# A change to a kernel

A Trainium2 kernel in raw Bass. Each change is traced through the code before it is run; then its result is given, and at the end why.

## The inputs

The reference program's inputs, by name, type and shape:

~~~text
x: float32 [32, 32, 512]
ctx_768: float32 [32, 257, 384]
mask_BxS2_bf1: bool [32, 257]
L0_xattn_Wq: float32 [512, 512]
L0_xattn_Wk: float32 [384, 512]
L0_xattn_Wv: float32 [384, 512]
L0_xattn_Wo: float32 [512, 512]
L0_attn_Wq: float32 [512, 512]
L0_attn_Wk: float32 [512, 512]
L0_attn_Wv: float32 [512, 512]
L0_attn_Wo: float32 [512, 512]
L0_attn_bo: float32 [512]
L0_ffn_n1_w: float32 [512]
L0_ffn_qkv_w: float32 [1536, 512]
L0_ffn_o_w: float32 [512, 512]
L0_ffn_n2_w: float32 [512]
L0_ffn_gate_w: float32 [8, 512]
L0_ffn_up_w: float32 [2048, 512]
L0_ffn_down_w: float32 [512, 2048]
~~~

## The kernel

This version passes the check below. Parts that the changes do not touch are left out, as marked.

~~~python
from contextlib import ExitStack
import concourse.bass as bass
from concourse import mybir
F32 = mybir.dt.float32
F32R = mybir.dt.float32r
U8 = mybir.dt.uint8
ALU = mybir.AluOpType
ACT = mybir.ActivationFunctionType
AX = mybir.AxisListType
P = 128
D = 512
KC = D // P
CC = 3
HD = 32
SEQ = 32
NB = 32
KEYS = 257
MAIN = KEYS - 1
PAIRS = NB // 2
TILES = NB * SEQ // P
HALVES = 2
HT = TILES // HALVES
HALF = HT * P
# ... lines 24 to 31 left out
CREDIT = 1
# ... lines 33 to 39 left out
USE_UP = (36, 44)
USES = 52 // 2
FREES = 36 // 2
class Chain:
    def __init__(self, eng, sem):
        self.eng, self.sem, self.base, self.n = eng, sem, 0, 0
    def step(self, ins):
        ins.then_inc(self.sem, 1)
        self.n += 1
# ... lines 49 to 51 left out
        self.before, self.per = self.base + self.n, per
# ... lines 53 to 59 left out
def stand_alone(eng, passed):
    eng.sem_inc(passed, 1)
def product(pe, out, left, right, first, last):
    pe.matmul(out, left[0], right[0], start=first, stop=False)
    pe.matmul(out, left[0], right[1], start=False, stop=False)
    return pe.matmul(out, left[1], right[0], start=False, stop=last)
class Shared:
    def __init__(self, nc, stack):
        self.raw = stack.enter_context(nc.sbuf_tensor("raw", [P, KC, D], F32))
        self.heads_raw = stack.enter_context(nc.sbuf_tensor("heads_raw", [P, KC, HALF], F32R))
# ... lines 70 to 75 stand in the diff
        self.gate_step = stack.enter_context(nc.semaphore("gate_step"))
        self.causal_step = stack.enter_context(nc.semaphore("causal_step"))
        self.unit_in = [stack.enter_context(nc.semaphore(f"unit_in{i}")) for i in range(2)]
        self.heads_in = stack.enter_context(nc.semaphore("c_heads_in"))
def load_heads(sp, shared, heads_dram, h):
    sp.dma_start(shared.heads_raw[:].bitcast(F32).rearrange("p t d -> p (t d)").rearrange("p (q n) -> p q n", q=HPAIRS),
                 heads_dram.rearrange("(h q) p n -> h p q n", h=HALVES)[bass.ds(h, 1)]
                 .rearrange("o p q n -> (o p) q n")).then_inc(shared.heads_in, 16)
def build(nc, x, ctx_main, ctx_last, mask, wq, wk, wv, units, gate, n1, n2, bo, out):
    heads_dram = nc.dram_tensor("heads_scratch", (PAIRS, P, 256), F32, kind="Internal").ap()
    vlast_dram = nc.dram_tensor("vlast_scratch", (NB, 4, P), F32, kind="Internal").ap()
    with ExitStack() as stack:
        banks = {}
        for name in ("proj0", "proj1", "tr0", "tr1", "s0", "s1", "o0", "o1"):
            banks[name] = stack.enter_context(nc.psum_tensor(name, [P, 512], F32))
        ident = stack.enter_context(nc.sbuf_tensor("ident", [P, P], F32))
        shared = Shared(nc, stack)
# ... lines 93 to 95 left out
def cross_attention(nc, banks, ident, shared, x, ctx_main, ctx_last, mask, wq, wk, wv,
# ... lines 97 to 99 left out
    with ExitStack() as stack:
        def sb(name, shape, dt=F32):
            return stack.enter_context(nc.sbuf_tensor(name, shape, dt))
        def sem(name):
            return stack.enter_context(nc.semaphore(name))
        def split_pair(name, shape):
            return sb(name + "_hi", shape, F32R), sb(name + "_lo", shape, F32R)
        proj = [banks["proj0"], banks["proj1"]]
        tr = [banks["tr0"], banks["tr1"]]
        score_bank = [banks["s0"], banks["s1"], *tr]
        out_bank = [banks["o0"], banks["o1"]]
        wv_raw, wq_raw = sb("wv_raw", [P, CC, D]), shared.raw
        wk_s, wv_s, wq_s = split_pair("wk", [P, CC, D]), split_pair("wv", [P, CC, D]), split_pair("wq", [P, KC, D])
# ... lines 113 to 118 left out
        ctx_s = [split_pair(f"ctx{i}", [P, CC, 512]) for i in range(2)]
# ... lines 120 to 123 left out
        probs = sb("probs", [P, 2, KC, KEYS])
        v_last = probs[0:NB, 0, :, 0:P]
        probs_t = sb("probs_t", [P, 2, 2, KC, P])
        x_raw = sb("x_raw", [P, D])
# ... lines 128 to 134 stand in the diff
        rstd = sb("rstd", [P, 1])
        minus_half = sb("minus_half", [P, 1])
# ... lines 137 to 143 left out
        passed_pool, passed_dve, passed_sp = sem("passed_pool"), sem("passed_dve"), sem("passed_sp")
# ... lines 145 to 159 left out
        k_done = [sem(f"k_done{i}") for i in range(2)]
        v_full = [sem(f"v_full{i}") for i in range(2)]
        v_done = [sem(f"v_done{i}") for i in range(2)]
        s_full, s_read = sem("s_full"), sem("s_read")
        bias_ready, exp_done = sem("bias_ready"), sem("exp_done")
        pt_full = [sem(f"pt_full{i}") for i in range(2)]
        pt_done = [sem(f"pt_done{i}") for i in range(2)]
# ... lines 167 to 170 left out
        def _(sp):
# ... lines 172 to 203 left out
            sp.dma_start(shared.gate_raw[:], gate).then_inc(shared.const_in, 16)
            for row, vector in zip(shared.rows, (n1, n2, bo)):
                sp.dma_start(row[:], vector.unsqueeze(0).to_broadcast([P, D])).then_inc(shared.const_in, 16)
            sp.wait_ge(w_lo, 4)
            for v in range(2):
                sp.dma_start(shared.raw[:, 2 * v:2 * v + 2, :], units[0, :, 2 * v:2 * v + 2, :]
                             ).then_inc(shared.unit_in[v], 16)
# ... lines 211 to 223 left out
            for par in range(2):
                sp.wait_ge(heads_out[par], 16 * TILES // HALVES + CREDIT)
# ... lines 226 to 229 left out
        def _(pool):
            chain = Chain(pool, pool_step)
            pool.sem_inc(v_full[1], CREDIT)
            def split_ctx(t, par):
                q = 2 * t + par
                wait(pool, s_read, 8 * q - 8 + KC)
# ... lines 236 to 239 left out
                wait(pool, v_full[1], 2 * q - 2 + CREDIT)
# ... lines 241 to 262 left out
            pool.memset(q_diag[:], 0.0).then_inc(diag_zero, 1)
            for part in gate_s:
                pool.memset(part[:].bitcast(F32), 0.0).then_inc(gate_step, 1)
            pool.memset(shared.causal[:], 0.0).then_inc(shared.causal_step, 1)
            pool.wait_ge(shared.causal_step, 1)
            for b in range(4):
                rows = slice(32 * b, 32 * b + 32)
                pool.affine_select(out=shared.causal[rows, :], in_=shared.causal[rows, :], compare_op=ALU.is_ge,
                                   fill=-BIG, base=0, pattern=[[-1, SEQ]], channel_multiplier=1
                                   ).then_inc(shared.causal_step, 1)
                pool.wait_ge(shared.causal_step, b + 2)
# ... lines 274 to 282 left out
        def _(act):
            def copy_k(t, par, j):
                q = 2 * t + par
                act.wait_ge(k_full[0], 2 * q + j + 1)
                act.activation(k_t[par][:, 2 * j, :, 0:MAIN],
                               proj[0][:].rearrange("p (b n) -> p b n", b=2), ACT.Copy).then_inc(k_done[0], 1)
            def copy_v(t, par, j):
                q = 2 * t + par
                act.wait_ge(v_full[0], 2 * q + j + 1)
                act.activation(v_sb[par][:, j, 0, :], proj[0][:], ACT.Copy).then_inc(v_done[0], 1)
            def exps(t, par, b):
# ... lines 294 to 299 left out
                last.then_inc(exp_done, 1)
            def copy_pt(t, par, b):
                q = 2 * t + par
                act.wait_ge(pt_full[0], 2 * q + b + 1)
                act.activation(probs_t[:, b, 0].rearrange("p g n -> p (g n)"), tr[0][:], ACT.Copy
                               ).then_inc(pt_done[0], 1)
            def copy_xt(t):
                act.wait_ge(xt_full, t + 1)
                act.activation(x_t[0][:].rearrange("p c n -> p (c n)"), tr[0][:], ACT.Copy).then_inc(xt_hi, 1)
# ... lines 309 to 315 left out
            for n, (raw, parts) in enumerate(((wk_raw, wk_s), (wv_raw, wv_s), (wq_raw, wq_s))):
                act.wait_ge(w_in[n], 16)
                act.activation(parts[0][:], raw[:], ACT.Copy).then_inc(w_hi, 1)
# ... lines 319 to 332 left out
            act.wait_ge(shared.const_in, 64)
            act.wait_ge(gate_step, 2)
            act.activation(gate_s[0][:, :, 0:NE], shared.gate_raw[:], ACT.Copy).then_inc(gate_step, 1)
# ... lines 336 to 362 left out
        def _(dve):
            chain = Chain(dve, dve_step)
            def copy_k(t, par, j):
                q = 2 * t + par
                dve.wait_ge(k_full[1], 2 * q + j + 1)
                dve.tensor_copy(k_t[par][:, 2 * j + 1, :, 0:MAIN],
                                proj[1][:].rearrange("p (b n) -> p b n", b=2)).then_inc(k_done[1], 1)
# ... lines 370 to 373 left out
            def copy_v(t, par, j):
                q = 2 * t + par
                dve.wait_ge(v_full[1], 2 * q + j + 1 + CREDIT)
                dve.tensor_copy(v_sb[par][:, j, 1, :], proj[1][:]).then_inc(v_done[1], 1)
            def mask_max(t, par):
                q = 2 * t + par
                dve.wait_ge(mask_ready, q + 1)
                for b in range(2):
                    for g in range(KC):
                        dve.wait_ge(s_full, 8 * q + 4 * b + g + 1)
                        stand_alone(dve, passed_dve)
                        dve.tensor_tensor_reduce(
                            out=probs[:, b, g, :], in0=score_bank[g][:, 0:KEYS], in1=mask_bias[par][:, b, :],
                            scale=1.0, scalar=-3.0e38, op0=ALU.add, op1=ALU.max,
                            accum_out=row_max[:, b, g:g + 1]).then_inc(s_read, 1)
                    dve.wait_ge(s_read, 8 * q + 4 * b + 4 + KC)
                    dve.tensor_scalar(exp_bias[:, b, :], row_max[:, b, :], -SCALE, None, ALU.mult
                                      ).then_inc(bias_ready, 1)
            def copy_pt(t, par, b):
                q = 2 * t + par
                dve.wait_ge(pt_full[1], 2 * q + b + 1)
                dve.tensor_copy(probs_t[:, b, 1].rearrange("p g n -> p (g n)"), tr[1][:]).then_inc(pt_done[1], 1)
# ... lines 396 to 410 left out
            def copy_q_rows(t):
                dve.wait_ge(q_full, t + 1)
                dve.tensor_copy(q_sb[:], tr[1][:]).then_inc(q_copied, 1)
# ... lines 414 to 420 left out
            def finish_heads(t, par):
                q = 2 * t + par
                dve.wait_ge(exp_done, 2 * q + 2)
# ... lines 424 to 444 left out
            dve.sem_inc(s_read, KC)
# ... lines 446 to 507 left out
        def _(pe):
            def keys(t, par, j, on=(0, 1)):
                q = 2 * t + par
                pe.wait_ge(ctx_ready, q + 1)
                if True:
                    for bank in on:
                        g = 2 * j + bank
                        if j == 0:
                            wait(pe, v_done[bank], 2 * q)
                        else:
                            pe.wait_ge(k_done[bank], 2 * q + 1)
                        for c in range(CC):
# ... lines 520 to 538 stand in the diff
                    pe.wait_ge(k_done[bank], 2 * q + 2)
                pe.wait_ge(k_last_ready, q + 1)
                pe.wait_ge(q_diag_ready, 2 * t + 2)
                for b in range(2):
                    for g in range(KC):
                        pe.wait_ge(s_read, 8 * q + 4 * b + g + 1)
                        pe.matmul(score_bank[g][:, 0:KEYS], q_diag[:, 4 * g + 2 * par + b, :],
                                  k_t[par][:, g, b, 0:KEYS], start=True, stop=True).then_inc(s_full, 1)
            def transpose_x(t):
                pe.wait_ge(x_hat_ready, t + 1)
                if not isinstance(t, int):
                    pe.wait_ge(s_read, 16 * t + KC - 1)
# ... lines 551 to 553 left out
            def queries(t):
                pe.wait_ge(xt_lo, t + 1)
                if not isinstance(t, int):
                    pe.wait_ge(s_read, 16 * t + KC)
                for c in range(KC):
                    last = product(pe, tr[1][:], [s[:, c, :] for s in x_t], [w[:, c, :] for w in wq_s],
                                   c == 0, c == KC - 1)
                last.then_inc(q_full, 1)
            def transpose_q(t):
                pe.wait_ge(q_copied, t + 1)
# ... lines 564 to 579 stand in the diff
                    pe.wait_ge(v_done[bank], 2 * q + 2)
                pe.wait_ge(pv_read, q + CREDIT)
                for b in range(2):
                    for c in range(2):
                        pe.wait_ge(pt_done[c], 2 * q + b + 1 + CREDIT)
                    for g in range(KC):
                        for c in range(2):
                            last = pe.matmul(out_bank[b][:, g * P:(g + 1) * P], probs_t[:, b, c, g, :],
# ... lines 588 to 599 left out
            for c in range(CC):
                last = product(pe, proj[1][:], [s[:, c, :] for s in last_s], [w[:, c, :] for w in wv_s],
                               c == 0, c == CC - 1)
# ... lines 603 to 606 left out
            keys(0, 0, 0)
            pe.wait_ge(w_lo, 4)
# ... lines 609 to 623 stand in the diff
                keys(t + 1, 0, 0, (0,))
                transpose_x(t + 1)
                keys(t + 1, 0, 0, (1,))
                queries(t + 1)
                keys(t + 1, 0, 1, (0,))
# ... lines 629 to 641 stand in the diff
    out_halves = out.rearrange("(h t p) d -> h p t d", h=HALVES, p=P)
    with ExitStack() as stack:
        def sb(name, shape, dt=F32):
            return stack.enter_context(nc.sbuf_tensor(name, shape, dt))
        def sem(name):
            return stack.enter_context(nc.semaphore(name))
        def split_pair(name, shape):
            return sb(name + "_hi", shape, F32R), sb(name + "_lo", shape, F32R)
        proj = [banks["proj0"], banks["proj1"]]
        tr = [banks["tr0"], banks["tr1"]]
        score_bank = [banks["s0"], banks["s1"]]
        out_bank = [banks["o0"], banks["o1"]]
        down_bank = score_bank + out_bank
        gate_bank, gate_t_bank = score_bank
        unit_raw = [shared.raw[:, 2 * i:2 * i + 2, :] for i in range(2)]
        unit_s = [split_pair(f"unit{i}", [P, KC, D]) for i in range(RING)]
        res = sb("res", [P, HT, D])
        y = sb("y", [P, HT, D])
        heads_s = split_pair("heads_s", [P, KC, HALF])
# ... lines 661 to 667 stand in the diff
        pt_diag = [sb(f"pt_diag{i}", [P, 16, P]) for i in range(2)]
        pr_t = sb("pr_t", [P, 16, SEQ])
        act_buf = [sb(f"act_buf{i}", [P, HALF]) for i in range(2)]
        h_s = split_pair("h_s", [P, 8, HALF])
        gate_s, causal = shared.gate_s, shared.causal
        logits = sb("logits", [NE, HALF])
        n1_all, n2_all, bo_all = shared.rows
# ... lines 675 to 678 left out
        root_in = sb("root_in", [P, 2, HT])
        rstd = sb("c_rstd", [P, 2, HT])
# ... lines 681 to 683 left out
        top = sb("top", [P, HT, NE])
        g_small = sb("g_small", [P, 5, HT])
# ... lines 686 to 692 stand in the diff
        pool_step, dve_step = sem("c_pool_step"), sem("c_dve_step")
        p_full = [sem(f"p_full{i}") for i in range(2)]
        p_free = [sem(f"p_free{i}") for i in range(2)]
# ... lines 696 to 702 stand in the diff
        pt_low, pt_high = sem("pt_low"), sem("pt_high")
        var_ready, rstd_ready = sem("c_var_ready"), sem("c_rstd_ready")
# ... lines 705 to 713 left out
        def unit_used(u, h):
# ... lines 715 to 718 left out
                return proj_full(last_use[u], h)
            if u in (11, 15):
                return down_half, 2 * h + (1 if u == 11 else 2) + CREDIT
            return down_full, 8 * h + (4 if u == 12 else 8) + CREDIT
        heads_raw = shared.heads_raw[:].bitcast(F32).rearrange("p t d -> p (t d)")
        block = stack.enter_context(nc.Block())
        @block.sync
        def _(sp):
            def load_unit(h, u):
                for v in range(2):
                    wait(sp, unit_ready, 2 * (NU * h + u) + v - 1)
                    sp.dma_start(unit_raw[v], units[u, :, 2 * v:2 * v + 2, :]).then_inc(unit_in[v], 16)
            def half(h):
# ... lines 732 to 744 left out
            with sp.Fori(0, HALVES - 1) as h:
# ... lines 746 to 748 left out
                for par in range(2):
                    sp.wait_ge(shared.heads_out[par], 16 * TILES + CREDIT)
# ... lines 751 to 758 left out
            sp.wait_ge(stored, 16 * HT * HALVES + CREDIT)
        @block.gpsimd
        def _(pool):
            chain = Chain(pool, pool_step)
            def low_unit(h, u, vs=(0, 1)):
                hi, lo = unit_s[u % RING]
                for v in vs:
                    pool.wait_ge(unit_hi, 2 * (NU * h + u) + v + 1)
                    stand_alone(pool, passed_pool)
# ... lines 768 to 773 stand in the diff
                chain.step(pool.tensor_scalar(root_in[:, 0, t:t + 1], mean_var[:, t, 1:2], LN_EPS, None, ALU.add))
                chain.wait()
                pool.tensor_tensor(rstd[:, 0, t:t + 1], root_in[:, 0, t:t + 1], minus_half[:], ALU.pow
                                   ).then_inc(rstd_ready, 1)
            def root_square(h, stage, t):
                pool.wait_ge(square_ready, 8 * h + 4 * (stage - 1) + t + 1 + CREDIT)
                stand_alone(pool, passed_pool)
                chain.step(pool.tensor_scalar(root_in[:, 1, t:t + 1], square_sum[:, t:t + 1], 1.0 / D, RMS_EPS,
                                              ALU.mult, ALU.add))
                chain.wait()
# ... lines 784 to 791 stand in the diff
                chain.base = chain.before + per * h
                low_unit(h, 0)
                low_unit(h, 1, (0,))
                root_var(h, 0, 0)
                low_unit(h, 1, (1,))
                root_var(h, 0, 1)
                root_var(h, 0, 2)
# ... lines 799 to 806 stand in the diff
                root_var(h, 1, 2)
                root_square(h, 1, 1)
# ... lines 809 to 816 stand in the diff
                    low_unit(h, u)
            chain.leave(HALVES)
        @block.scalar
        def _(act):
            def high_unit(h, u, vs=(0, 1)):
                if vs[0] == 0:
                    act.wait_ge(*unit_used(u - RING, h))
                for v in vs:
                    act.wait_ge(unit_in[v], 16 * (NU * h + u + 1))
                    act.activation(unit_s[u % RING][0][:, 2 * v:2 * v + 2, :], unit_raw[v], ACT.Copy
                                   ).then_inc(unit_hi, 1)
            def high_xt(h, stage, t):
                n = 4 * stage + t
                act.wait_ge(t_full[n % 2], 6 * h + n // 2 + 1)
                act.activation(xt_s[0][:, :, t * P:(t + 1) * P],
                               tr[n % 2][:].rearrange("p (c n) -> p c n", c=KC), ACT.Copy).then_inc(t_hi, 1)
            def copy_v(h, layer, t):
                n = USE_V[layer] + t
                act.wait_ge(*proj_full(n, h))
                act.activation(v_tok[:, t, :], proj[n % 2][:], ACT.Copy).then_inc(p_free[n % 2], 1)
# ... lines 837 to 843 left out
            def copy_q(h, layer, m):
                act.wait_ge(*proj_full(USE_KQ[layer] + 2 * m + 1, h))
                act.activation(q_t[m % 2][:], proj[1][:], ACT.Copy).then_inc(p_free[1], 1)
# ... lines 847 to 855 left out
            def high_heads(h, layer, m):
                n = 4 * layer + m
                act.wait_ge(at_full[n % 2], 4 * h + n // 2 + 1)
                act.activation(heads_s[0][:, m, :], out_bank[n % 2][:], ACT.Copy).then_inc(heads_hi, 1)
            def square(h, stage, t):
# ... lines 861 to 864 left out
                act.wait_ge(square_ready, 8 * h + 4 * (stage - 1) + t + CREDIT)
                act.activation(act_buf[0][:], y[:, t, :], ACT.Square, accum_out=square_sum[:, t:t + 1]
                               ).then_inc(square_ready, 1)
            def attention(h, layer):
                ahead = (5, 9)[layer]
                for m in range(KC):
# ... lines 871 to 876 left out
                    if m == 3:
                        high_unit(h, ahead, (1,))
                    if m >= 2:
                        high_heads(h, layer, m - 2)
                    if m >= 1:
# ... lines 882 to 891 stand in the diff
                act.activation(heads_s[0][:].rearrange("p g (n i) -> p g n i", i=SEQ),
                               heads_raw.rearrange("p (n g i) -> p g n i", g=4, i=SEQ),
                               ACT.Copy).then_inc(heads_hi, 1)
                high_unit(h, 1)
                high_xt(h, 0, 0)
                high_xt(h, 0, 1)
# ... lines 898 to 910 stand in the diff
                square(h, 1, 2)
# ... lines 912 to 916 left out
                high_unit(h, 7)
# ... lines 918 to 932 left out
                act.activation(logits[:], gate_bank[0:NE, :], ACT.Copy).then_inc(logits_ready, 1)
# ... lines 934 to 956 left out
        def _(dve):
            chain = Chain(dve, dve_step)
            def low_xt(h, stage, t):
                n = 4 * stage + t
                at = slice(t * P, (t + 1) * P)
                dve.wait_ge(t_hi, 12 * h + n + 1)
                dve.tensor_tensor(xt_s[1][:, :, at], tr[n % 2][:].rearrange("p (c n) -> p c n", c=KC),
                                  xt_s[0][:, :, at].bitcast(F32), ALU.subtract).then_inc(t_free[n % 2], 1)
            def low_raw_heads(h, t):
                dve.wait_ge(heads_hi, 9 * h + 1)
                at = slice(t * P, (t + 1) * P)
                dve.tensor_tensor(heads_s[1][:, :, at].rearrange("p g (n i) -> p g n i", i=SEQ),
                                  heads_raw.rearrange("p (n g i) -> p g n i", g=4, i=SEQ)[:, :, 4 * t:4 * t + 4],
                                  heads_s[0][:, :, at].rearrange("p g (n i) -> p g n i", i=SEQ).bitcast(F32),
                                  ALU.subtract).then_inc(heads_lo, 1)
            def low_heads(h, layer, m):
                n = 4 * layer + m
                dve.wait_ge(heads_hi, 9 * h + 1 + n + 1)
                dve.tensor_tensor(heads_s[1][:, m, :], out_bank[n % 2][:], heads_s[0][:, m, :].bitcast(F32),
                                  ALU.subtract).then_inc(heads_lo, 1)
            def add_res(h, stage, t):
# ... lines 978 to 982 left out
                dve.tensor_tensor(row, proj[n % 2][:], row, ALU.add).then_inc(p_free[n % 2], 1)
# ... lines 984 to 989 left out
            def x_hat_free(h, stage, t):
                if t >= 2:
                    dve.wait_ge(t_full[t % 2], 6 * h + (4 * stage + t) // 2)
            def layer_norm(h, stage, t):
                dve.wait_ge(rstd_ready, 8 * h + 4 * stage + t + 1)
                if stage == 0:
                    x_hat_free(h, 0, t)
                    dve.tensor_scalar(x_hat[t % 2][:], res[:, t, :], mean_var[:, t, 0:1], rstd[:, 0, t:t + 1],
                                      ALU.subtract, ALU.mult).then_inc(x_hat_ready, 1)
                else:
                    dve.tensor_scalar(y[:, t, :], res[:, t, :], mean_var[:, t, 0:1], rstd[:, 0, t:t + 1],
                                      ALU.subtract, ALU.mult).then_inc(y_ready, 1)
            def rms_norm(h, stage, t):
                dve.wait_ge(rms_ready, 8 * h + 4 * (stage - 1) + t + 1)
# ... lines 1004 to 1007 left out
            def softmax(h, layer, m):
                n = 4 * layer + m
                bank = score_bank[n % 2][:].rearrange("p (n j) -> p n j", j=SEQ)
                dve.wait_ge(sc_full[n % 2], 4 * h + n // 2 + 1)
                if layer == 1:
                    chain.step(dve.tensor_tensor(masked[:], bank, causal[:].unsqueeze(1).to_broadcast([P, 16, SEQ]), ALU.add))
                    chain.wait()
                    bank = masked[:]
# ... lines 1016 to 1019 left out
            def softmax_end(h, layer, m):
# ... lines 1021 to 1029 left out
                chain.step(dve.tensor_tensor(pr[:], pr[:], r_den[:].unsqueeze(2).to_broadcast([P, 16, SEQ]), ALU.mult))
# ... lines 1031 to 1034 left out
                for b in (2, 3):
                    rows = slice(32 * b, 32 * b + 32)
# ... lines 1037 to 1051 stand in the diff
                stand_alone(dve, passed_dve)
                for t in range(HT):
                    chain.step(dve.max(top[:, t, :], gate_t_bank[:, t * NE:(t + 1) * NE]))
                chain.wait()
                chain.step(dve.tensor_copy(g_small[:, 0, :], top[:, :, 0]))
                chain.wait()
                dve.tensor_tensor(top[:], top[:], g_small[:, 0, :].unsqueeze(2).to_broadcast([P, HT, NE]),
                                  ALU.subtract).then_inc(top_ready, 1)
# ... lines 1060 to 1079 left out
            def low_h(h, f, j):
                k = 8 * f + j
                dve.wait_ge(h_hi, 16 * h + k + 1)
                dve.scalar_tensor_tensor(h_s[1][:, j, :], act_buf[j % 2][:], 0.5, h_s[0][:, j, :].bitcast(F32),
                                         ALU.mult, ALU.subtract).then_inc(h_lo, 1)
            def add_down(h, f, t):
                dve.wait_ge(down_full, 8 * h + 4 * f + t + 1 + CREDIT)
# ... lines 1087 to 1093 stand in the diff
                chain.base = chain.before + per * h
                low_raw_heads(h, 0)
# ... lines 1096 to 1114 left out
                dve.wait_ge(stored, 16 * HT * h + CREDIT)
# ... lines 1116 to 1143 left out
                for f in range(2):
# ... lines 1145 to 1152 left out
                    for t in range(HT):
                        add_down(h, f, t)
                        if f == 1:
                            dve.wait_ge(down_read, 8 * h + 4 * f + t + 1 + CREDIT)
                            dve.tensor_tensor(y[:, t, :], y[:, t, :], res[:, t, :], ALU.add).then_inc(final, 1)
            chain.leave(HALVES)
        @block.tensor
        def _(pe):
            def project(h, stage, t, cs=range(KC)):
                n = USE_WO[stage] + t
                u = (0, 4, 8)[stage]
                if stage == 0:
                    if t == 0:
                        pe.wait_ge(silu_ready, 16 * h + CREDIT)
                    pe.wait_ge(heads_lo, 12 * h + t + 1)
                if cs[0] == 0:
                    pe.wait_ge(*proj_free(n, h))
                for c in cs:
                    if t == 0 and c % 2 == 0:
                        pe.wait_ge(unit_ready, 2 * (NU * h + u) + c // 2 + 1)
                    if t == 0 and stage:
                        pe.wait_ge(heads_lo, 12 * h + HT + 4 * (stage - 1) + c + 1)
                    last = product(pe, proj[n % 2][:], [s[:, c, t * P:(t + 1) * P] for s in heads_s],
                                   [s[:, c, :] for s in unit_s[u % RING]], c == 0, c == KC - 1)
                if c == KC - 1:
                    last.then_inc(p_full[n % 2], 1)
            def transpose_x(h, stage, t):
                n = 4 * stage + t
                pe.wait_ge(x_hat_ready, 12 * h + n + 1)
                pe.wait_ge(t_free[n % 2], 6 * h + n // 2 + CREDIT)
                for c in range(KC):
                    last = pe.transpose(tr[n % 2][:, c * P:(c + 1) * P], x_hat[n % 2][:, c * P:(c + 1) * P], ident[:])
                last.then_inc(t_full[n % 2], 1)
            def values(h, layer, t):
                n = USE_V[layer] + t
                u = (1, 5)[layer]
                if t == 0:
                    pe.wait_ge(unit_ready, 2 * NU * h + 2 * u + 2)
                pe.wait_ge(t_free[t % 2], 6 * h + (4 * layer + t) // 2 + 1 + CREDIT)
                pe.wait_ge(*proj_free(n, h))
                for c in range(KC):
                    last = product(pe, proj[n % 2][:], [s[:, c, t * P:(t + 1) * P] for s in xt_s],
                                   [s[:, c, :] for s in unit_s[u % RING]], c == 0, c == KC - 1)
                last.then_inc(p_full[n % 2], 1)
            def features(h, u, n, m, half=None):
                if m == 0:
                    pe.wait_ge(unit_ready, 2 * NU * h + 2 * u + 2)
                k = n - USE_UP[0]
                if k < 2:
                    pe.wait_ge(*proj_free(n, h))
                else:
                    pe.wait_ge(silu_ready, 16 * h + k - 1 + CREDIT)
                at = slice(0, HALF) if half is None else slice(half * HALF // 2, (half + 1) * HALF // 2)
                for c in range(KC):
                    last = product(pe, proj[n % 2][:, at], [s[:, c, m * P:(m + 1) * P] for s in unit_s[u % RING]],
                                   [s[:, c, at] for s in xt_s], c == 0, c == KC - 1)
                if half != 0:
                    last.then_inc(p_full[n % 2], 1)
# ... lines 1211 to 1214 left out
            def scores(h, layer, m):
# ... lines 1216 to 1223 left out
                for t in range(HT):
                    for b in range(4):
                        rows = slice(32 * b, 32 * b + 32)
                        last = pe.matmul(score_bank[n % 2][rows, t * P:(t + 1) * P],
                                         q_t[m % 2][:, t * P + 32 * b:t * P + 32 * b + 32],
                                         k_diag[m % 2][:, 4 * t + b, :], start=True, stop=True)
                last.then_inc(sc_full[n % 2], 1)
            def attend(h, layer, m):
                n = 4 * layer + m
                pe.wait_ge(pt_low, 8 * h + n + 1 + CREDIT)
                pe.wait_ge(pt_high, 8 * h + n + 1)
                if n < 2:
                    pe.wait_ge(down_read, 8 * h + CREDIT)
                else:
                    pe.wait_ge(heads_lo, 12 * h + HT + n - 1)
                for t in range(HT):
                    for a in range(4):
                        rows = slice(32 * a, 32 * a + 32)
                        last = pe.matmul(out_bank[n % 2][rows, t * P:(t + 1) * P],
                                         v_tok[:, t, m * P + 32 * a:m * P + 32 * a + 32],
                                         pt_diag[m % 2][:, 4 * t + a, :], start=True, stop=True)
                last.then_inc(at_full[n % 2], 1)
            def attention(h, layer):
# ... lines 1247 to 1259 left out
                    project(h, layer + 1, 1, (c,))
                attend(h, layer, 3)
# ... lines 1262 to 1269 stand in the diff
                                   c == 0, c == KC - 1)
                last.then_inc(gate_full, 1)
            def gate_transpose(h):
                pe.wait_ge(logits_ready, h + 1)
                stand_alone(pe, passed_pe)
                for t in range(HT):
# ... lines 1276 to 1278 left out
            def down(h, f):
                for d in range(2):
# ... lines 1281 to 1283 left out
                    for t in range(HT):
                        if d == 0 and f == 0:
                            if t < 2:
                                pe.wait_ge(top_ready, h + 1)
                            else:
                                pe.wait_ge(heads_lo, 12 * h + 12)
                        elif d == 0:
                            pe.wait_ge(down_read, 8 * h + t + 1 + CREDIT)
                        for c in range(KC):
                            last = product(pe, down_bank[t][:], [s[:, 4 * d + c, t * P:(t + 1) * P] for s in h_s],
                                           [s[:, c, :] for s in unit_s[u % RING]],
# ... lines 1295 to 1297 left out
                        elif t == HT - 1:
# ... lines 1299 to 1301 left out
            with pe.Fori(0, HALVES) as h:
# ... lines 1303 to 1331 left out
                pe.wait_ge(t_free[1], 6 * h + 5 + CREDIT)
# ... lines 1333 to 1340 stand in the diff
                    for j in range(2 if f == 0 else 0, 8):
                        features(h, (9, 13)[f] + j // 4, USE_UP[f] + j, j % 4)
# ... lines 1343 to 1381 left out
~~~

## The check

Each version is built for the chip and then run in the instruction-level simulator with its race detector on. The run must end, and the outputs must be finite and agree with the reference within bounds. A version can fail by a data race, a semaphore race, a deadlock, NaN or inf, wrong values, a read of memory that it has not written, or a refusal by the build. The simulator fills memory that was never written with NaN and refuses most reads of bytes that still belong to an earlier tile. The race detector takes semaphore waits and drains, with what follows from them, as order. Queue order serves between TensorE's matmuls and transposes, except in the row-tile case below; on another engine it does not order a compute instruction's write after an earlier compute instruction's read, whatever the distance. It also counts as data races, when nothing orders them, two engines on one PSUM bank and 32-partition quadrant, reads included; two matmuls from different row tiles of one tiling mode into one bank and quadrant; and two Pool instructions in which different Q7 cores both read or both write the same 16 partitions, the cores being counted from each operand's start partition. A wait on an engine's compute instruction covers its earlier compute instructions. Most reads of SBUF or PSUM bytes last written under another tensor's name are refused, padding included.

## Change 1, to the kernel above

~~~diff
--- before.py
+++ after.py
@@ -70,6 +70,7 @@
         self.gate_raw = stack.enter_context(nc.sbuf_tensor("gate_raw", [P, KC, NE], F32))
         self.gate_s = [stack.enter_context(nc.sbuf_tensor(f"gate_{part}", [P, KC, P], F32R)) for part in ("hi", "lo")]
         self.rows = [stack.enter_context(nc.sbuf_tensor(name, [P, D], F32)) for name in ("n1_all", "n2_all", "bo_all")]
+        self.diag = stack.enter_context(nc.sbuf_tensor("diag", [P, 16, P], F32))
         self.causal = stack.enter_context(nc.sbuf_tensor("causal", [P, SEQ], F32))
         self.heads_out = [stack.enter_context(nc.semaphore(f"heads_out{i}")) for i in range(2)]
         self.const_in = stack.enter_context(nc.semaphore("const_in"))
@@ -128,7 +129,7 @@
         x_hat = sb("x_hat", [P, D])
         x_t = split_pair("x_t", [P, KC, P])
         q_sb = sb("q_sb", [P, D])
-        q_diag = sb("q_diag", [P, 4 * 4, P])
+        q_diag = shared.diag
         stats = sb("stats", [P, 6])
         mean_var = sb("mean_var", [P, 2])
         var_eps = sb("var_eps", [P, 1])
@@ -520,19 +521,18 @@
                             last = product(pe, proj[bank][:], [w[:, c, g * P:(g + 1) * P] for w in wk_s],
                                            [s[:, c, :] for s in ctx_s[par]], c == 0, c == CC - 1)
                         last.then_inc(k_full[bank], 1)
-            def values(t, par, bs=(0, 1)):
-                q = 2 * t + par
-                for b in bs:
-                    for bank in range(2):
-                        if b == 0:
-                            pe.wait_ge(k_done[bank], 2 * q + 2)
-                        else:
-                            pe.wait_ge(v_done[bank], 2 * q + 1)
-                        at = slice(MAIN * b + P * bank, MAIN * b + P * bank + P)
-                        for c in range(CC):
-                            last = product(pe, proj[bank][:], [s[:, c, at] for s in ctx_s[par]],
-                                           [w[:, c, :] for w in wv_s], c == 0, c == CC - 1)
-                        last.then_inc(v_full[bank], 1)
+            def values(t, par, b, on=(0, 1)):
+                q = 2 * t + par
+                for bank in on:
+                    if b == 0:
+                        pe.wait_ge(k_done[bank], 2 * q + 2)
+                    else:
+                        pe.wait_ge(v_done[bank], 2 * q + 1)
+                    at = slice(MAIN * b + P * bank, MAIN * b + P * bank + P)
+                    for c in range(CC):
+                        last = product(pe, proj[bank][:], [s[:, c, at] for s in ctx_s[par]],
+                                       [w[:, c, :] for w in wv_s], c == 0, c == CC - 1)
+                    last.then_inc(v_full[bank], 1)
             def scores(t, par):
                 q = 2 * t + par
                 for bank in range(2):
@@ -564,16 +564,16 @@
                 for g in range(KC):
                     last = pe.transpose(tr[0][:, g * P:(g + 1) * P], q_sb[:, g * P:(g + 1) * P], ident[:])
                 last.then_inc(qt_full, 1)
-            def transpose_probs(t, par):
-                q = 2 * t + par
-                pe.wait_ge(s_read, 8 * q + 8 + KC)
-                for b in range(2):
-                    pe.wait_ge(exp_done, 2 * q + b + 1)
-                    for c in range(2):
-                        pe.wait_ge(pt_done[c], 2 * q + b + CREDIT)
-                        for g in range(KC):
-                            last = pe.transpose(tr[c][:, g * P:(g + 1) * P], probs[:, b, g, c * P:(c + 1) * P], ident[:])
-                        last.then_inc(pt_full[c], 1)
+            def transpose_probs(t, par, b):
+                q = 2 * t + par
+                if b == 0:
+                    pe.wait_ge(s_read, 8 * q + 8 + KC)
+                pe.wait_ge(exp_done, 2 * q + b + 1)
+                for c in range(2):
+                    pe.wait_ge(pt_done[c], 2 * q + b + CREDIT)
+                    for g in range(KC):
+                        last = pe.transpose(tr[c][:, g * P:(g + 1) * P], probs[:, b, g, c * P:(c + 1) * P], ident[:])
+                    last.then_inc(pt_full[c], 1)
             def attend(t, par):
                 q = 2 * t + par
                 for bank in range(2):
@@ -609,15 +609,18 @@
             queries(0)
             keys(0, 0, 1)
             transpose_q(0)
-            values(0, 0)
+            values(0, 0, 0)
+            values(0, 0, 1)
             def even_pair(t):
                 scores(t, 0)
                 keys(t, 1, 0)
                 keys(t, 1, 1)
-                transpose_probs(t, 0)
-                values(t, 1, (0,))
+                transpose_probs(t, 0, 0)
+                values(t, 1, 0, (0,))
+                transpose_probs(t, 0, 1)
+                values(t, 1, 0, (1,))
                 attend(t, 0)
-                values(t, 1, (1,))
+                values(t, 1, 1)
             with pe.Fori(0, TILES - 1) as t:
                 even_pair(t)
                 scores(t, 1)
@@ -629,13 +632,16 @@
                 transpose_q(t + 1)
                 keys(t + 1, 0, 1, (1,))
                 pe.wait_ge(q_diag_ready, 2 * t + 4)
-                transpose_probs(t, 1)
-                values(t + 1, 0, (0,))
+                transpose_probs(t, 1, 0)
+                values(t + 1, 0, 0, (0,))
+                transpose_probs(t, 1, 1)
+                values(t + 1, 0, 0, (1,))
                 attend(t, 1)
-                values(t + 1, 0, (1,))
+                values(t + 1, 0, 1)
             even_pair(TILES - 1)
             scores(TILES - 1, 1)
-            transpose_probs(TILES - 1, 1)
+            for b in range(2):
+                transpose_probs(TILES - 1, 1, b)
             attend(TILES - 1, 1)
 def rest_of_layer(nc, banks, ident, shared, x, heads_dram, units, out):
     x_halves = x.rearrange("(h t p) d -> h p t d", h=HALVES, p=P)
@@ -661,7 +667,7 @@
         xt_s = sb("xt_s_hi", [P, KC, HALF], F32R), shared.heads_raw
         x_hat = [sb(f"c_x_hat{i}", [P, D]) for i in range(2)]
         q_t = [sb(f"q_t{i}", [P, HALF]) for i in range(2)]
-        k_diag = [sb(f"k_diag{i}", [P, 16, P]) for i in range(2)]
+        k_diag = [shared.diag, sb("k_diag1", [P, 16, P])]
         v_tok = sb("v_tok", [P, HT, D])
         masked = sb("masked", [P, 16, SEQ])
         pr = sb("pr", [P, 16, SEQ])
@@ -686,7 +692,7 @@
         weight = sb("weight", [P, HT])
         passed_pool, passed_dve, passed_pe = sem("c_passed_pool"), sem("c_passed_dve"), sem("c_passed_pe")
         passed_sp = sem("c_passed_sp")
-        kdiag_ready, ptdiag_ready = sem("kdiag_ready"), sem("ptdiag_ready")
+        diag_ready = sem("diag_ready")
         unit_in, heads_in = shared.unit_in, shared.heads_in
         unit_hi, unit_ready, down_half = sem("unit_hi"), sem("unit_ready"), sem("down_half")
         x_in = [sem(f"c_x_in{i}") for i in range(HT)]
@@ -696,7 +702,7 @@
         t_full = [sem(f"t_full{i}") for i in range(2)]
         t_hi, x_hat_ready = sem("t_hi"), sem("c_x_hat_ready")
         t_free = [sem(f"t_free{i}") for i in range(2)]
-        heads_hi, heads_lo = sem("heads_hi"), sem("heads_lo")
+        heads_hi, heads_lo, heads_whole = sem("heads_hi"), sem("heads_lo"), sem("heads_whole")
         sc_full = [sem(f"sc_full{i}") for i in range(2)]
         at_full = [sem(f"at_full{i}") for i in range(2)]
         shifted, exp_ready, transposed = sem("shifted"), sem("exp_ready"), sem("transposed")
@@ -768,6 +774,11 @@
                     at = slice(2 * v, 2 * v + 2)
                     pool.tensor_tensor(lo[:, at, :], unit_raw[v], hi[:, at, :].bitcast(F32), ALU.subtract
                                        ).then_inc(unit_ready, 1)
+            def low_heads(h, layer):
+                pool.wait_ge(heads_whole, 2 * h + layer + 1)
+                stand_alone(pool, passed_pool)
+                pool.tensor_tensor(heads_s[1][:, 2, :], act_buf[1][:], heads_s[0][:, 2, :].bitcast(F32),
+                                   ALU.subtract).then_inc(heads_lo, 1)
             def root_var(h, stage, t):
                 pool.wait_ge(var_ready, 8 * h + 4 * stage + t + 1)
                 stand_alone(pool, passed_pool)
@@ -784,8 +795,7 @@
                 pool.tensor_tensor(rstd[:, 1, t:t + 1], root_in[:, 1, t:t + 1], minus_half[:], ALU.pow
                                    ).then_inc(rms_ready, 1)
             chain.step(pool.memset(minus_half[:], -0.5))
-            for i in range(2):
-                pool.memset(k_diag[i][:], 0.0).then_inc(kdiag_ready, 1)
+            pool.memset(k_diag[1][:], 0.0).then_inc(diag_ready, 1)
             per = 16
             chain.enter(0, per)
             with pool.Fori(0, HALVES) as h:
@@ -799,8 +809,10 @@
                 low_unit(h, 2, (0,))
                 root_var(h, 0, 3)
                 low_unit(h, 2, (1,))
-                for u in range(3, 7):
+                for u in range(3, 6):
                     low_unit(h, u)
+                low_heads(h, 0)
+                low_unit(h, 6)
                 root_var(h, 1, 0)
                 root_var(h, 1, 1)
                 root_square(h, 1, 0)
@@ -809,8 +821,10 @@
                 root_square(h, 1, 2)
                 root_var(h, 1, 3)
                 root_square(h, 1, 3)
-                for u in range(7, 11):
+                for u in range(7, 10):
                     low_unit(h, u)
+                low_heads(h, 1)
+                low_unit(h, 10)
                 for t in range(HT):
                     root_square(h, 2, t)
                 for u in range(11, NU):
@@ -882,10 +896,11 @@
                         copy_pt(h, layer, m - 1)
                 exp(h, layer, 3)
                 high_heads(h, layer, 2)
-                high_unit(h, ahead + 1)
+                act.activation(act_buf[1][:], out_bank[0][:], ACT.Copy).then_inc(heads_whole, 1)
                 copy_pt(h, layer, 3)
+                high_unit(h, ahead + 1, (0,))
                 high_heads(h, layer, 3)
-            act.wait_ge(ptdiag_ready, 2)
+                high_unit(h, ahead + 1, (1,))
             with act.Fori(0, HALVES) as h:
                 high_unit(h, 0)
                 act.wait_ge(heads_in, 16 * h + 16)
@@ -898,13 +913,13 @@
                 high_unit(h, 2)
                 copy_v(h, 0, 0)
                 high_xt(h, 0, 2)
-                high_unit(h, 3)
                 copy_v(h, 0, 1)
                 high_xt(h, 0, 3)
+                high_unit(h, 3)
                 copy_v(h, 0, 2)
                 copy_v(h, 0, 3)
                 high_unit(h, 4)
-                act.wait_ge(kdiag_ready, 2)
+                act.wait_ge(diag_ready, 3)
                 attention(h, 0)
                 square(h, 1, 0)
                 square(h, 1, 1)
@@ -1037,15 +1052,16 @@
                     last = dve.tensor_copy(pt_diag[m % 2][rows, :, rows], pr_t[rows])
                 last.then_inc(pt_high, 1)
             def attention(h, layer):
+                if layer == 0:
+                    for t in range(HT):
+                        chain.step(dve.tensor_tensor(res[:, t, :], res[:, t, :], bo_all[:], ALU.add))
                 for m in range(KC):
                     softmax(h, layer, m)
                     if m == 3:
-                        low_heads(h, layer, 2)
+                        low_heads(h, layer, 1)
                     softmax_end(h, layer, m)
-                    if layer == 0:
-                        chain.step(dve.tensor_tensor(res[:, m, :], res[:, m, :], bo_all[:], ALU.add))
-                    if m in (1, 2):
-                        low_heads(h, layer, m - 1)
+                    if m == 1:
+                        low_heads(h, layer, 0)
                 low_heads(h, layer, 3)
             def gate_top(h):
                 dve.wait_ge(gate_t_full, h + 1)
@@ -1087,7 +1103,7 @@
                 dve.scalar_tensor_tensor(y[:, t, :], down_bank[t][:], weight[:, t:t + 1], y[:, t, :],
                                          ALU.mult, ALU.add).then_inc(down_read, 1)
             for i in range(2):
-                dve.memset(pt_diag[i][:], 0.0).then_inc(ptdiag_ready, 1)
+                dve.memset(pt_diag[i][:], 0.0).then_inc(diag_ready, 1)
             per = 63
             chain.enter(0, per)
             with dve.Fori(0, HALVES) as h:
@@ -1262,8 +1278,6 @@
                 project(h, layer + 1, 0, (3,))
                 project(h, layer + 1, 1, (3,))
             def gate_logits(h):
-                for bank in range(2):
-                    pe.wait_ge(t_free[bank], 6 * h + 6 + CREDIT)
                 pe.wait_ge(shifted, 8 * h + 8)
                 for c in range(KC):
                     last = product(pe, gate_bank[:], [s[:, c, :] for s in gate_s], [s[:, c, :] for s in xt_s],
@@ -1333,8 +1347,10 @@
                 features(h, 9, USE_UP[0], 0, half=0)
                 transpose_x(h, 2, 3)
                 features(h, 9, USE_UP[0] + 1, 1, half=0)
+                for bank in range(2):
+                    pe.wait_ge(t_free[bank], 6 * h + 6 + CREDIT)
+                features(h, 9, USE_UP[0], 0, half=1)
                 gate_logits(h)
-                features(h, 9, USE_UP[0], 0, half=1)
                 features(h, 9, USE_UP[0] + 1, 1, half=1)
                 gate_transpose(h)
                 for f in range(2):
~~~

### Trace

1. The diff, in order.
- `shared.diag` is new; `q_diag` and `k_diag[0]` both become it, and `k_diag[1]` stays private.
- Phase 1 PE: `values` is split by `b` and bank, `transpose_probs` by `b`, and the two are interleaved.
- `kdiag_ready` and `ptdiag_ready` become `diag_ready`; `heads_whole` is new.
- Pool gains `low_heads` for slice 2 of each layer: it reads `act_buf[1]`, writes `heads_s[1][:, 2, :]` and increments `heads_lo`.
- Pool drops the memset of `k_diag[0]`.
- ACT copies `out_bank[0]` to `act_buf[1]`, moves `high_unit(h, 3)`, splits `high_unit(ahead + 1)` and waits `diag_ready` 3.
- DVE moves the `bo_all` adds to the front, moves `low_heads(1)` to m == 3 and drops `low_heads(2)`.
- PE moves the `t_free` waits ahead of `features(..., half=1)`, and `gate_logits` after it.

2. Does `k_diag[0]` have its zeros? `pool.memset(q_diag[:], 0.0)` writes the same tensor under the same name. Scores use 128 features by four heads of 32, so live values should sit in 32 x 32 diagonal blocks in both uses. The writers of the blocks are left out. The K copy in phase 2 follows a projection by PE, and a PE completion covers PE's phase 1 reads. Nothing printed contradicts this reuse.

3. `diag_ready`: Pool adds 1 and DVE adds 2, total 3. `act.wait_ge(diag_ready, 3)` needs every increment, so their order is immaterial. It stands before `attention(h, 0)`, ahead of any `copy_pt`.

4. Phase 1, q = 0. Transposes of b = 0 increment `pt_full[c]`, then `values(t, 1, 0, (0,))` waits `k_done[0]` 2(2t+1)+2, then transposes of b = 1 wait `pt_done[c]` 2q+1+CREDIT. Per bank the order of `v_full` increments is unchanged. The `s_read` wait at b == 0 precedes both halves in PE's queue. A cycle would need ACT to take `copy_pt` of b = 1 before the K copy of the next pair; that ACT order is left out.

5. `bo_all` adds: could they overwrite `res` while `layer_norm(h, 0, t)` still reads it? DVE queue order does not order that. The adds used to follow `softmax`, which waits `sc_full`. Now they follow whatever stands ahead of `attention(h, 0)` in lines 1096-1114. All tiles of `xt_s[1]` are needed before `softmax(h, 0, 0)` can get scores, so `low_xt(h, 0, 3)` precedes on DVE. It waits `t_hi` 12h+4, which follows `x_hat_ready` 12h+4 through PE and ACT. The read is covered. Four chain steps before, four after, so `per` 63 holds.

6. `features(h, 9, USE_UP[0], 0, half=1)` needs `xt_s` tiles 2 and 3. The moved waits `t_free[bank]` 6h+6+CREDIT now stand before it, and `gate_logits` keeps `shifted` 8h+8. PE does not wait on ACT between those, and `gate_transpose` comes after both halves.

7. `act_buf[1]` and the new Pool operands. Pool waits `heads_whole` 2h+layer+1, which covers ACT's preceding `high_heads(h, layer, 2)`. Operands are SBUF, shape [P, 512], as Pool requires, since it has no PSUM port. Reuse of `act_buf[1]` in layer 1 comes after PE waited for `heads_lo` 12h+8 and then signalled `at_full`. `out_bank[0]` is rewritten by n = 4 after the same wait, for which Pool's increment (after the ACT copy) is needed. Pool order: `low_unit` 3 to 5, `low_heads(0)`, `low_unit(6)`; ACT's unit 5 is issued before the whole copy and unit 6 after, so no cycle there.

8. `heads_lo` now has two producers. Run h = 0, layer 0. Raw heads bring it to 4 (DVE). `low_heads(0)` brings 5 (DVE, end of m = 1). Then DVE runs `softmax(3)`, `low_heads(1)`, `softmax_end(3)`, `low_heads(3)`. Pool adds one for slice 2. PE waits: `attend` n = 2 at 5, project c = 1 at 6, project c = 2 at 7, `attend` n = 3 at 6, project c = 3 at 8.

9. Can the 7 be met by DVE's slice 3? That needs `attend(3)`. The printed order shows `project(h, layer + 1, 1, (c,))` before `attend(h, layer, 3)`, and only c = 3 after it. With c = 2 before it, 7 means 0, 1 and 2. The wait at 8 and the later 12h+12 take all increments.

10. Can the 6 be met by Pool's slice 2 in place of DVE's slice 1? Pool's path is: ACT `exp(h, layer, 3)` after `softmax(3)`, `high_heads(2)` after `attend(2)`, the copy with `heads_whole`, then Pool. `attend(2)` waits `pt_low` and `pt_high` for n = 2, from `softmax_end(2)`, and `heads_lo` 5. `low_heads(1)` is issued after `softmax(3)`, so it lies after all these DVE points. `exp(3)` needs `softmax(3)`, not the instruction behind it. No printed edge runs from `low_heads(1)` to Pool's subtraction. Before the change, slices 0, 1, 2, 3 were all DVE increments, and the count named its slice.

11. One thing could order them: project c = 1 standing before `attend(2)` in PE's queue, so that slice 1 is awaited before slice 2 exists. Lines 1247 to 1259 are left out. The visible tail is a `(c,)` loop one level in, directly before `attend(3)`; it looks like a loop over c = 0 to 2, with `attend(2)` ahead of it. Then at c = 1 the wait for 12h+6 can be met by either engine, and PE would read `heads_s[1][:, 1, :]` with slice 1 unordered. In likely timing DVE wins, so values would come out right, but the ambiguity remains. Layer 1 repeats it at 12h+10.

12. Forecast. Spaces, zeros, `diag_ready`, `bo_all` and the gate order hold as far as the printed lines show. The weak place is `heads_lo`, incremented by DVE for slice 1 and Pool for slice 2 with no order between them, and waited for at 6 by PE. A semaphore race is the expected first failure; a data race on `heads_s[1]` is its companion. A pass is possible if the unseen PE lines put project c = 1 ahead of `attend(2)`.

Verdict before the run: it fails with a semaphore race (chance of passing: 36 in 100).

### Result

The version failed with a semaphore race.

~~~text
SemaphoreRace: Pool (I-1961) increments semaphore 190:heads_lo from 6 to 7 and is not ordered after PE (I-3951)'s wait for it >= 6, which can be met by DVE (I-3012) (incremented it to 6) and also by this update: on hardware the wait may pass after either.
~~~

## Trying a fix

Steps 10 and 11 found it: PE (I-3951) waits for `heads_lo` 6, DVE (I-3012) supplies slice 1, and Pool (I-1961) is the unordered slice 2. Pool must wait for 12h+HT+4*layer+2 first; that keeps the moved DVE work and mends layer 1 too.

~~~diff
--- before.py
+++ after.py
@@ -777,4 +777,5 @@
             def low_heads(h, layer):
                 pool.wait_ge(heads_whole, 2 * h + layer + 1)
+                pool.wait_ge(heads_lo, 12 * h + HT + 4 * layer + 2)
                 stand_alone(pool, passed_pool)
                 pool.tensor_tensor(heads_s[1][:, 2, :], act_buf[1][:], heads_s[0][:, 2, :].bitcast(F32),
~~~

Pool's increment now follows DVE's slice 1, so a wait for 6 or 10 names its slice. DVE needs only `heads_hi` for slice 1 and `softmax(3)`, both ahead of ACT's whole copy, so no cycle closes. PE's wait for 7 needs slice 3 to come later; that holds if project c = 2 stands before `attend(3)`, which is likely. An unseen fault around `act_buf[1]` or `out_bank[0]` remains the main risk. Chance of passing: 77 in 100.

The patched version passed the check.

The pass confirms that Pool's wait orders its increment behind DVE's slice 1 and closes no cycle in the simulator; the patched version was not run on a chip. The patch cures the fault. It gives up any overlap of Pool's slice 2 with DVE's slice 1, and keeps the rest of the change. "Pool must wait" is too strong: a semaphore of Pool's own would also name the slice. The place of project c = 2 before `attend(3)` follows from the printed order, which has only c = 3 after it.

## Why change 1 failed

The deciding rule is the message's: a wait that either of two unordered increments can meet is a race. An increment that the wait did not count is safe once it is ordered after those that it did count, and DVE's queue gave that order before the change.

If `project` with c = 1 is the wait, a chip could multiply slice 1's low part before DVE writes it (not run). At `attend(3)`, the `pt_high` wait already covers `low_heads(1)`. The printed lines leave the chip's case open.

The trace in hindsight. Step 10 decided it: "No printed edge runs from `low_heads(1)` to Pool's subtraction."

Steps 2, 4 and 11 rested on left-out lines, and step 11 guessed the loop over c. The result settles the doubt over `heads_lo`. The companion data race named in step 12 was not reported; in the patched version Pool's increment comes after slice 1, so the count can no longer reach PE's threshold without it.

To carry over. When part of a counted series of increments moves to another engine, list every wait on that semaphore by value and check that the new engine's increment cannot stand in for one still owed by the old engine; otherwise order the new increment behind the owed one, or behind the wait that counts the owed one, or use one semaphore per producer.
